# A change to a kernel

A Trainium2 kernel in raw Bass. Each change is traced through the code before it is run; then its result is given, and at the end why.

## The inputs

The reference program's inputs, by name, type and shape:

~~~text
x: float32 [4, 1024, 256]
ctx_1024: float32 [4, 154, 256]
mask_BxSxS2_if1: int32 [4, 1024, 154]
L0_attn_Wd_q_w: float32 [256, 128]
L0_attn_Wd_q_b: float32 [128]
L0_attn_Wu_q_w: float32 [128, 256]
L0_attn_Wu_q_b: float32 [256]
L0_attn_Wq_r_w: float32 [128, 256]
L0_attn_Wq_r_b: float32 [256]
L0_attn_Wk_r_w: float32 [256, 256]
L0_attn_Wk_r_b: float32 [256]
L0_attn_Wd_kv_w: float32 [256, 128]
L0_attn_Wd_kv_b: float32 [128]
L0_attn_Wu_k_w: float32 [128, 256]
L0_attn_Wu_k_b: float32 [256]
L0_attn_Wu_v_w: float32 [128, 256]
L0_attn_Wu_v_b: float32 [256]
L0_attn_Wo_w: float32 [256, 256]
L0_attn_Wo_b: float32 [256]
L0_xattn_W0: float32 [256, 256]
L0_xattn_b0: float32 [256]
L0_xattn_W1: float32 [256, 256]
L0_xattn_b1: float32 [256]
L0_xattn_W2: float32 [256, 256]
L0_xattn_b2: float32 [256]
L0_xattn_W3: float32 [256, 256]
L0_xattn_b3: float32 [256]
L0_ffn_choice_w: float32 [8, 256]
L0_ffn_w1: float32 [8, 256, 512]
L0_ffn_w2: float32 [8, 512, 256]
~~~

## The kernel

This version passes the check below. Parts that the changes do not touch are left out, as marked.

~~~python
from contextlib import ExitStack
import numpy as np
import concourse.bass as bass
from concourse import mybir
F32 = mybir.dt.float32
BF16 = mybir.dt.bfloat16
I32 = mybir.dt.int32
U32 = mybir.dt.uint32
ALU = mybir.AluOpType
ACT = mybir.ActivationFunctionType
AX = mybir.AxisListType
P = 128
B, S, D = 4, 1024, 256
H = 16
HD = D // H
SK = 154
SKR = SK - P
T = S // P
C = D // P
N = 512
HALVES = S // N
LAT = 128
E, F = 8, 512
CAP = S * 2 // E
EPS = 1e-5
TERMS = [(0, 0), (0, 1), (0, 2), (1, 0), (1, 1), (2, 0)]
KQ = HD * len(TERMS)
KM = KQ + 3
MASKED = -float(2 ** 120)
SCALE_SELF = float(1.0 / np.sqrt(np.float32(H + LAT + LAT)))
SCALE_CROSS = float(1.0 / np.sqrt(np.float32(HD)))
G = 2
TILES = G * HALVES
NG = H // G
V32 = 32
# ... lines 36 to 39 left out
FRONT = TURN_IN + TURN_CTX + LATENTS + [("q", "D")] * 8 + [("k", "D")] * 8 + VALUES
# ... lines 41 to 56 left out
FIRST, EACH, LAST = Plan(FRONT), Plan(MID + TURN_IN + TURN_CTX + LATENTS, WOVEN), Plan(MID, BACK)
class Place:
    def __init__(self, plan, b=0):
        self.plan, self.b, self.nth, self.waited = plan, b, plan.nth, {}
    def made(self, upto):
        before = 0 if self.plan is FIRST else self.b * len(EACH.items) + len(FRONT)
        return before + (upto + START)
    def taken(self, engine, upto):
        ahead = 10 ** 6
        before = (0 if self.plan is FIRST
                  else self.b * EACH.taken(engine, ahead) + FIRST.taken(engine, ahead))
        return before + (self.plan.taken(engine, upto) + START)
    def bank(self, idx):
        return (idx - self.plan.start[idx]) % 8
    def piece(self, i):
        name, n = (("q", 4 * (i // 2) + 2 + i % 2) if i < 4 else ("k", 4 * (i // 2 - 2) + 2 + i % 2) if i < 8
                   else ("kx", 0) if i == 8 else ("qx", i - 9))
        return self.nth(name, n)
# ... lines 75 to 93 stand in the diff
        if last <= st - LAG:
# ... lines 95 to 114 stand in the diff
COPIED = 16
BITS = 30
AT_ONCE = 2
TRIES = 2 ** AT_ONCE - 1
TURNS = BITS // AT_ONCE
COLS = 5
UNITS = 2 * B
ORDER_SELF = schedule(SM_SELF // NG, ST_SELF // NG, 12, TURN_SELF)
# ... lines 123 to 130 stand in the diff
SM_ALL, ST_ALL = SM_SELF + SM_CROSS, ST_SELF + ST_CROSS
def decoder_block(nc, a, out):
    ctx = ExitStack()
    with ctx:
        def sb(name, shape, dt=F32):
            return ctx.enter_context(nc.sbuf_tensor(name, shape, dt))
        def sem(name):
            return ctx.enter_context(nc.semaphore(name))
        def dram(name, shape, dt):
            return nc.dram_tensor(name, shape, dt, kind="Internal").ap()
        PS = ctx.enter_context(nc.psum_tensor("banks", [P, 8, N], F32))
        q_parts = dram("q_parts", (3, D, S), BF16)
        k_parts = dram("k_parts", (3, D, S), BF16)
        kx_parts = dram("kx_parts", (P, 3, C, SK), BF16)
# ... lines 145 to 147 left out
        identb = sb("identb", [P, P], BF16)
# ... lines 149 to 165 left out
        wch = sb("wch", [P, C, E])
# ... lines 167 to 169 left out
        oT = sb("oT", [P, NG, N])
        early = oT[:, :, :].rearrange("p g n -> p (g n)")
        mask_i = early[:, 0:T * SK].bitcast(I32).rearrange("p (t k) -> p t k", k=SK)
        xT = sb("xT", [P, C, S])
        cxT = sb("cxT", [P, C, SK])
        maskb = sb("maskb", [P, T, 160], BF16)
        pT = sb("pT", [P, RING_P, N])
        full, rest = pT[:, 4:6, :], pT[:, 6:8, :]
        ctkv = sb("ctkv", [P, S])
        z = sb("z", [P, T, D])
        iota_f = z[:, 0, :]
        part = sb("part", [P, RING, 3, N], BF16)
        qst = sb("qst", [P, H, S], BF16)
        kst = sb("kst", [P, H, S], BF16)
        kxst = sb("kxst", [P, H, 160], BF16)
# ... lines 185 to 192 stand in the diff
        rz = sb("rz", [P, 2, H])
        xb = sb("xb", [P, T, D])
        st6 = sb("st6", [P, T, 6])
        mv = sb("mv", [P, T, 2])
        ve = sb("ve", [P, T])
        rstd = sb("rstd", [P, T])
        lg = sb("lg", [P, T, E])
        lgm = sb("lgm", [P, T])
        lge = sb("lge", [P, T, E])
        lgs = sb("lgs", [P, T])
        prob = sb("prob", [P, T, B * E])
        room_k = kst[:, :, :].rearrange("p h n -> p (h n)").bitcast(F32)
        x = room_k[:, 0:T * D].rearrange("p (t d) -> p t d", d=D)
        xTf = room_k[:, T * D:2 * T * D].rearrange("p (c n) -> p c n", c=C)
        by_cos = room_k[:, 2 * T * D:2 * T * D + C * N].rearrange("p (c n) -> p c n", c=C)
        by_sin = room_k[:, 2 * T * D + C * N:2 * T * D + 2 * C * N].rearrange("p (c n) -> p c n", c=C)
        cx = room_k[:, 3 * T * D:3 * T * D + 2 * D].rearrange("p (t d) -> p t d", d=D)
        ctq = room_k[:, 3 * T * D + 2 * D:3 * T * D + 2 * D + S]
        q_room = qst[:, :, :].rearrange("p h n -> p (h n)").bitcast(F32)
        k_room = kst[:, :, :].rearrange("p h n -> p (h n)").bitcast(F32)
# ... lines 213 to 227 left out
        BE = B * E
# ... lines 229 to 240 left out
        step = tries(vroom((TRIES + 1) * BE))
# ... lines 242 to 290 left out
        s_mask = sem("mask_ready")
# ... lines 292 to 295 left out
        s_p4 = sem("parts_ready")
        s_pw = [sem(f"parts_stored{i}") for i in range(RING)]
        s_ql = [sem(f"q_stack_loaded{i}") for i in range(2)]
        s_kl = [sem(f"k_stack_loaded{i}") for i in range(2)]
        s_kx = sem("kx_stack_loaded")
# ... lines 301 to 306 stand in the diff
        s_st = sem("scores_ready")
        s_ex = sem("exp_ready")
        s_pu = sem("exp_used")
        s_ave = sem("values_taken")
        s_z = sem("stats_ready")
# ... lines 312 to 321 left out
        def wait_apart(eng, *waits):
            values = [v if isinstance(v, int) else eng.to_reg(v) for v in waits[1::2]]
            eng.wait_ge(s_id, 1)
            for semaphore, value in zip(waits[0::2], values):
                eng.wait_ge(semaphore, value)
        from_one = [s_xb, s_item, s_mask, s_p2, s_evd, s_eva, s_x2, s_nt, s_ne, s_gt, s_y, s_si, s_te, s_ye,
                    s_pk, s_pe2] + s_pw + s_nl
        @blk.sync
        def _(sp):
            for semaphore in from_one:
                sp.sem_inc(semaphore, START)
            def load_x(b):
                if not isinstance(b, int):
                    wait_apart(sp, s_pu, (b - 1) * ST_ALL + ST_SELF)
                sp.dma_start(x[:, :, :], ROWS_P(a["x"][bass.ds(b * S, S), :])).then_inc(s_x, 16)
                sp.dma_start(cx[:, 0, :], a["ctx"][bass.ds(b * SK, P), :]).then_inc(s_x, 16)
                sp.dma_start(cx[0:SKR, 1, :], a["ctx"][bass.ds(b * SK + P, SKR), :]).then_inc(s_x, 16)
# ... lines 339 to 367 left out
            def rows_of(parts, c, half):
                rows = parts.rearrange("k (h c d) n -> k c h d n", c=C, d=HD // C)
# ... lines 370 to 374 left out
            def load_minus_max(b, n, g):
                sp.wait_ge(s_ne, b * 2 * NG + n + 1 + START)
                for p in range(3):
                    sp.dma_start(qst[KQ + p:KQ + p + 1, g * G:(g + 1) * G, :],
                                 nmT[p * G:(p + 1) * G, n % 2, :]).then_inc(s_nl[n % 2], 16)
# ... lines 380 to 385 left out
            def store_keys(b):
# ... lines 387 to 390 left out
                sp.dma_start(kst[KQ:KM, :, :].rearrange("p h (a n) -> p (h a) n", n=P),
                             onesb[0:KM - KQ, :].rearrange("p (a n) -> p a n", a=1).to_broadcast(
                                 [KM - KQ, H * T, P])).then_inc(s_on, 16)
# ... lines 394 to 396 left out
                for c in range(C):
                    for t, term in enumerate(TERMS):
                        src = kx_parts[:, term[1], c, :].rearrange("(h d) n -> d h n", d=HD)
                        sp.dma_start(kxst[t * HD:(t + 1) * HD, c * 8:(c + 1) * 8, 0:SK], src).then_inc(s_kx, 16)
# ... lines 401 to 438 left out
            sp.wait_ge(s_pu, B * ST_ALL)
# ... lines 440 to 446 left out
            with sp.Fori(0, E // 2 - 1) as i:
                for half in range(2):
                    wait_apart(sp, s_y, i * UNITS + B * (half + 1) + START)
                    load_expert(i * 2 + 2 + half, half)
            def load_sum(b):
                sp.wait_ge(s_sc[b], E * 32 + COPIED)
# ... lines 453 to 464 left out
            sp.wait_ge(s_x2, B * 16 + START)
        @blk.gpsimd
        def _(pool):
            steps = [0]
            def link(ins):
                steps[0] += 1
                ins.then_inc(s_pool, 1)
                pool.wait_ge(s_pool, steps[0])
# ... lines 473 to 486 left out
            for tile in (V[:, :, :, :], Vx[:, :, :], Vr[:, :, :]):
                link(pool.memset(tile, 0.0))
            link(pool.memset(V[:, :, :, HD:HD + 1], 1.0))
            link(pool.memset(Vx[:, :, HD:HD + 1], 1.0))
            link(pool.memset(Vr[:, :, HD:HD + 1], 1.0))
            link(pool.memset(kxst[:, :, :], 1.0))
            link(pool.memset(kxst[0:KQ, :, SK:160], 0.0))
            pool.memset(maskb[:, :, SK:160], MASKED).then_inc(s_ms, 1)
            def split(b, i0, i1):
                for i in range(i0, i1 + 1):
                    if i < i1:
                        p, r, cols = i % 2, i % RING, C * SK if i == 8 else N
# ... lines 499 to 501 left out
                        pool.tensor_tensor(rest[:, p, 0:cols], full[:, p, 0:cols], part[:, r, 0, 0:cols],
                                           ALU.subtract).then_inc(s_p2, 1)
                    if i > i0:
                        i -= 1
                        p, r, cols = i % 2, i % RING, C * SK if i == 8 else N
# ... lines 507 to 512 stand in the diff
                    pool.wait_ge(s_z, b * 4 + n * 2 + half + 1)
                    pool.tensor_tensor(rstd[:, tiles], ve[:, tiles], mhalf[:, tiles], ALU.pow).then_inc(s_rs, 1)
            def residual(b):
                wait_apart(pool, s_xl, b * 16 + 16)
                pool.tensor_tensor(xb[:, :, :], xb[:, :, :], brow[:, 1:2, :].to_broadcast([P, T, D]),
                                   ALU.add).then_inc(s_xb, 1)
            def mask_bias(b):
                wait_apart(pool, s_mi, b * 16 + 16)
                pool.tensor_scalar(maskb[:, :, 0:SK], mask_i[:, :, :], 0.0, MASKED, ALU.is_equal,
                                   ALU.mult).then_inc(s_mask, 1)
            def batch(b, more):
                rsqrt(b, 0)
                pool.wait_ge(s_ln, b * 2 * T + T)
# ... lines 526 to 531 stand in the diff
                if more:
# ... lines 533 to 542 stand in the diff
            pool.wait_ge(s_x2, B * 16 + START)
            for b in range(B):
                rows = slice(b * S, (b + 1) * S)
                pool.dma_start(acc_rows[rows, :], x2_rows[rows, :]).then_inc(s_sc[b], COPIED)
            for b in range(B):
                pool.wait_ge(s_sc[b], COPIED)
# ... lines 549 to 560 left out
            def experts(i, last):
                for u in range(UNITS):
                    half, b = divmod(u, B)
# ... lines 564 to 566 left out
                    if more:
                        wait_apart(pool, s_gt, i * UNITS + u + 1 + START)
                        gather(b, 1 - half)
                    wait_apart(pool, s_ye, i * UNITS + u + 1 + START, s_sc[b], (i * 2 + half) * 32 + COPIED)
# ... lines 571 to 574 left out
            with pool.Fori(0, E // 2 - 1) as i:
                experts(i, False)
            experts(E // 2 - 1, True)
# ... lines 578 to 580 left out
        def _(act):
            def taken_before(at, idx):
                act.wait_ge(s_item, at.made(idx + 1))
            def copy_item(at, idx, dst, cols=N):
                taken_before(at, idx)
                act.activation(dst, PS[:, at.bank(idx), 0:cols], ACT.Copy).then_inc(s_eva, 1)
            def part1(at, b, i, cols):
                p, r = i % 2, i % RING
                act.wait_ge(s_evd, at.taken("D", at.piece(i) + 1))
                act.wait_ge(s_pw[r], 48 * (b * PIECES_OF[r] + (i // RING)) + START)
                act.activation(part[:, r, 0, 0:cols], full[:, p, 0:cols], ACT.Copy).then_inc(s_p1, 1)
            def part2(b, i, cols):
# ... lines 593 to 618 stand in the diff
                        part1(at, b, i, C * SK if i == 8 else N)
                    if i > i0:
                        part2(b, i - 1, C * SK if i == 9 else N)
            def turned_half(at, name):
                for n in (1, 3):
                    copy_item(at, at.nth(name, n), xT[:, n // 2, (n % 2) * N:(n % 2 + 1) * N])
            def logits_exp(b):
                act.wait_ge(s_ls, b + 1)
                act.activation(lge[:, :, :], lg[:, :, :], ACT.Exp).then_inc(s_le, 1)
            def rest_of_batch(b, more):
                at = Place(EACH if more else LAST, b)
                turned_half(at, "oT")
# ... lines 631 to 646 stand in the diff
            with act.Fori(0, E // 2) as i:
                for u in range(UNITS):
                    k = u % 2
                    act.wait_ge(s_y, i * UNITS + u - 1 + START)
                    for fh in range(2):
                        act.wait_ge(s_h, i * UNITS * 2 + 2 * u + fh + 1)
                        act.activation(hT[k][:, 2 * fh:2 * fh + 2, :].rearrange("p f j -> p (f j)"),
                                       PS[:, 2 + 2 * k + fh, :], ACT.Silu).then_inc(s_si, 1)
            for b in range(B):
                act.wait_ge(s_fb, b + 1)
                for t in range(T // 2, T):
# ... lines 658 to 665 stand in the diff
            def link(ins, how=wait):
                chain["steps"] += 1
                ins.then_inc(s_dve, 1)
                how(dve, s_dve, chain["before"] + chain["steps"])
            def ready(at, idx):
                dve.wait_ge(s_item, at.made(idx + 1))
            def copy_item(at, idx, dst, cols=N):
                ready(at, idx)
                dve.tensor_copy(dst, PS[:, at.bank(idx), 0:cols]).then_inc(s_evd, 1)
            def full_free(b, i):
                dve.wait_ge(s_p2, b * PIECES + max(0, i - 1) + START)
            def roped(at, b, i):
                half, name, c0 = i % 4 // 2, "qk"[i // 4], (2, 6)[i // 4]
                idx = at.nth(name, 4 * half)
                cols = slice(half * N, (half + 1) * N)
                dve.wait_ge(s_evd, at.taken("D", idx))
                for c in range(C):
                    ready(at, idx + c)
                    dve.scalar_tensor_tensor(out=by_cos[:, c, :], in0=PS[:, at.bank(idx + c), :],
                                             scalar=bcol[:, c0 + 2 + c:c0 + 3 + c], in1=cosT[:, cols],
                                             op0=ALU.add, op1=ALU.mult)
                    dve.scalar_tensor_tensor(out=by_sin[:, c, :], in0=PS[:, at.bank(idx + c), :],
# ... lines 688 to 690 left out
                dve.tensor_tensor(by_cos[:, 0, :], by_cos[:, 0, :], by_sin[:, 1, :], ALU.subtract)
                link(dve.tensor_tensor(by_cos[:, 1, :], by_cos[:, 1, :], by_sin[:, 0, :], ALU.add))
                for c in range(C):
                    full_free(b, i + c)
                    ready(at, idx + 2 + c)
                    dve.scalar_tensor_tensor(out=full[:, c, :], in0=PS[:, at.bank(idx + 2 + c), :],
                                             scalar=bcol[:, c0 + c:c0 + c + 1], in1=by_cos[:, c, :],
                                             op0=ALU.add, op1=ALU.add).then_inc(s_evd, 1)
            def attention(b, n0, g0, order, cross):
                sm_group = (SM_CROSS if cross else SM_SELF) // NG
                for what, n in order:
# ... lines 702 to 738 stand in the diff
                        dve.wait_ge(s_xb, b * 2 + 2 + START)
                    else:
                        dve.wait_ge(s_x2, b * 16 + START)
                        dve.wait_ge(s_xb, b * 2 + 1 + START)
                for n in range(n0, n1):
                    idx, (chunk, c) = at.nth(name, n), divmod(n, 4)
                    ready(at, idx)
                    heads = PS[:, at.bank(idx), :].rearrange("p (h a k) -> p a h k", a=HALVES, k=V32)
                    sums = rz[:, n % 2, :].rearrange("p (a h) -> p a h", a=HALVES)
                    link(dve.reciprocal(sums, heads[:, :, :, HD]))
                    for a in range(HALVES):
                        ins = dve.tensor_tensor(
                            z[:, a * 4 + c, chunk * P:(chunk + 1) * P].rearrange("p (h k) -> p h k", k=HD),
                            heads[:, a, :, 0:HD],
                            sums[:, a, :].rearrange("p (h k) -> p h k", k=1).to_broadcast([P, H // 2, HD]), ALU.mult)
                    ins.then_inc(s_evd, 1)
            def residual_sum(at, name, half, meanwhile=None):
                for k in (2 * half, 2 * half + 1):
                    idx = at.nth(name, k)
                    ready(at, idx)
                    dve.tensor_tensor(z[:, 2 * k:2 * k + 2, :],
                                      PS[:, at.bank(idx), :].rearrange("p (t d) -> p t d", t=2),
# ... lines 761 to 766 left out
                link(ins, wait_apart)
# ... lines 768 to 772 left out
            def normalise(b, n, half):
                dve.wait_ge(s_rs, b * 4 + n * 2 + half + 1)
                for t in range(4 * half, 4 * half + 4):
                    dve.tensor_scalar(z[:, t, :], z[:, t, :], mv[:, t, 0:1], rstd[:, t:t + 1],
                                      ALU.subtract, ALU.mult).then_inc(s_ln, 1)
# ... lines 778 to 792 left out
            def values(at, b):
# ... lines 794 to 805 left out
                for c in range(C):
                    ins = dve.tensor_scalar(full[:, 0, c * SK:(c + 1) * SK],
                                            PS[:, at.bank(idx), c * SK:(c + 1) * SK],
# ... lines 809 to 812 left out
                dve.tensor_tensor(Vx[:, :, 0:HD], PS[:, at.bank(idx), 0:D].rearrange("p (h d) -> p h d", d=HD),
# ... lines 814 to 816 left out
                for j in range(TILES):
                    rows = slice(V32 * j, V32 * j + SKR)
                    ins = dve.tensor_tensor(
                        Vr[rows, :, 0:HD],
                        PS[rows, at.bank(idx), 0:D].rearrange("p (g j d) -> p g j d", j=G, d=HD)[:, :, j // HALVES, :],
                        brow[rows, 2, :].rearrange("p (g j d) -> p g j d", j=G, d=HD)[:, :, j // HALVES, :], ALU.add)
# ... lines 823 to 829 stand in the diff
                                  ALU.subtract).then_inc(s_ls, 1)
            def softmax_experts(b):
                wait_apart(dve, s_le, b + 1)
                link(dve.tensor_reduce(lgs[:, :], lge[:, :, :], AX.X, ALU.add))
                link(dve.reciprocal(lgm[:, :], lgs[:, :]))
                link(dve.tensor_tensor(prob[:, :, bass.ds(b * E, E)], lge[:, :, :],
                                       lgm[:, :].rearrange("p (t e) -> p t e", e=1).to_broadcast([P, T, E]),
                                       ALU.mult))
            def rest_of_batch(b, more):
                at = Place(EACH if more else LAST, b)
                chain["before"], chain["steps"] = b * DVE_STEPS + FIRST_STEPS, 0
                heads_out(at, b, "o", 0, T)
                turned_half(at, "oT")
# ... lines 843 to 845 left out
                for half in range(2):
                    copy_item(at, at.nth("x1T", 2 * half), xT[:, 0, half * N:(half + 1) * N])
# ... lines 848 to 905 left out
            dve.wait_ge(s_pu, B * ST_ALL)
# ... lines 907 to 909 left out
            before = made[0]
            with dve.Fori(0, TURNS) as n:
# ... lines 912 to 914 left out
                dve.wait_ge(s_r, n * 3 + before + 1)
# ... lines 916 to 922 left out
                dve.wait_ge(s_r, n * 3 + before + 2)
                dve.tensor_reduce(thr, cand.rearrange("p j n -> p n j"), AX.X, ALU.max).then_inc(s_r, 1)
                dve.wait_ge(s_r, n * 3 + before + 3)
# ... lines 926 to 947 left out
            def choose(n, e, b):
                wait_apart(dve, s_pk, n - 1 + START)
# ... lines 950 to 953 left out
            def take_choice(e, half, link):
                wait_apart(dve, s_pk, (e + 1) * B + START)
                dve.tensor_copy(picked[:, :, :, :].rearrange("p b j c -> p (b j c)"),
                                PS[:, 1, 0:B * 2 * COLS]).then_inc(s_pe2, 1)
                dve.wait_ge(s_pe2, e + 1 + START)
# ... lines 959 to 967 left out
            def turned(n, k):
                dve.wait_ge(s_gt, n + 1 + START)
                dve.tensor_copy(xgT[k].rearrange("p c j -> p (c j)"), PS[:, 0, :]).then_inc(s_te, 1)
            def gated(n, e, b, half):
                wait_apart(dve, s_y, n + 1 + START, s_sc[b], e * 32 + COPIED)
# ... lines 973 to 986 left out
            before = made[0]
            def experts(i, last):
                linked = [0]
                def link_e(ins):
                    linked[0] += 1
                    ins.then_inc(s_r, 1)
                    dve.wait_ge(s_r, i * STEPS + before + linked[0])
# ... lines 994 to 1036 left out
        def _(pe):
            def wait_taken(at, engine, upto):
                count = at.plan.taken(engine, upto)
                if count > at.waited.get(engine, -1):
# ... lines 1041 to 1050 left out
            def turn_tokens(at, name, src, per_tile=None):
                for n in range(4):
                    idx = at.nth(name, n)
                    for k in range(4):
# ... lines 1055 to 1057 left out
                        if k == 0:
                            ps = item(at, idx)
                        ins = pe.transpose(ps[:, k * P:(k + 1) * P], src[:, t, (n // 2) * P:(n // 2 + 1) * P],
                                           ident[:, :])
                    ins.then_inc(s_item, 1)
            def turn_normalised(at, b, name, n):
                for k in range(4):
                    half, chunk = divmod(k, 2)
                    idx = at.nth(name, k)
                    ps = item(at, idx)
                    if chunk == 0:
                        pe.wait_ge(s_ln, (b * 2 + n) * T + 4 * (half + 1))
                    for t in range(4):
                        ins = pe.transpose(ps[:, t * P:(t + 1) * P], z[:, 4 * half + t, chunk * P:(chunk + 1) * P],
                                           ident[:, :])
                    ins.then_inc(s_item, 1)
            def project(at, idx, w, rhs, half, m, cols=N):
                ps = item(at, idx)
                for c in range(C):
                    ins = pe.matmul(ps[:, 0:cols], w[:, c, m * P:(m + 1) * P], rhs[:, c, half * N:half * N + cols],
                                    start=(c == 0), stop=(c == C - 1))
                ins.then_inc(s_item, 1)
            def attention(b, n0, u0, g0, order, cross):
# ... lines 1081 to 1086 stand in the diff
                    elif what == "smax":
                        g, k = divmod(n, sm_group)
                        if k == 0 and g * G % 8 == 0:
                            if cross:
                                pe.wait_ge(s_mask, b + 1 + START)
                                pe.wait_ge(s_ql[g * G // 8], b * 192 + 192)
                                pe.wait_ge(s_kx, b * 192 + 192)
# ... lines 1094 to 1121 stand in the diff
                    elif what == "st":
                        g, k = divmod(n, per)
                        head, half = g * G + k % TILES // HALVES, k % HALVES
                        cols = slice(half * N, (half + 1) * N)
                        if k == 0:
                            if not cross and g == 0:
# ... lines 1128 to 1138 stand in the diff
                                            qst[0:KM, head, cols], start=True, stop=True)
                        elif k < TILES:
                            for t in range(4):
                                pe.matmul(ps[:, t * P:(t + 1) * P], maskb[:, 4 * half + t, 0:P], identb[:, :],
                                          start=(t == 0), stop=False, skip_group_check=True)
                            ins = pe.matmul(ps, kxst[0:KM, head, 0:P], qst[0:KM, head, cols],
                                            start=False, stop=True, skip_group_check=True)
                        else:
# ... lines 1147 to 1153 stand in the diff
                                              tile_position=(0, V32 * j))
                                ins = pe.matmul(rows, kxst[0:KM, head, P:P + V32], qst[0:KM, head, cols],
                                                start=False, stop=True, skip_group_check=True,
                                                tile_position=(0, V32 * j))
                        ins.then_inc(s_st, 1)
                    else:
                        g, k = divmod(n, per)
# ... lines 1161 to 1169 stand in the diff
                                            start=(kc == 0), stop=(kc == T - 1), tile_position=(0, V32 * j),
                                            skip_group_check=True)
                        elif k < TILES:
                            ins = pe.matmul(av[V32 * k:V32 * (k + 1), :], Vx[:, g * G + k // HALVES, :], pT[:, n % RING_P, :],
                                            start=True, stop=False, tile_position=(0, V32 * k),
                                            skip_group_check=True)
                        else:
                            for j in range(TILES):
                                rows = slice(V32 * j, V32 * j + SKR)
                                ins = pe.matmul(av[V32 * j:V32 * (j + 1), :], Vr[rows, g, :], pT[rows, n % RING_P, :],
                                                start=False, stop=True, skip_group_check=True,
                                                tile_position=(V32 * j, V32 * j))
                        ins.then_inc(s_pu, 1)
            def close_stage(b, cross):
                pe.wait_ge(s_smu, b * SM_ALL + (SM_ALL if cross else SM_SELF))
                pe.wait_ge(s_ex, b * ST_ALL + (ST_ALL if cross else ST_SELF))
                pe.wait_ge(s_ave, b * 2 * NG + (2 if cross else 1) * NG)
                pe.wait_ge(s_ne, b * 2 * NG + (2 if cross else 1) * NG + START)
            def o_tiles(at, name, n0, n1):
                for n in range(n0, n1):
                    idx, (chunk, c) = at.nth(name, n), divmod(n, 4)
                    ps = item(at, idx)
# ... lines 1192 to 1198 left out
            def output(at, t_name, y_name, w):
                taken_upto(at, at.nth(t_name, 3) + 1)
                for k in range(4):
                    idx = at.nth(y_name, k)
                    ps = item(at, idx)
# ... lines 1204 to 1211 left out
            def turn_ctx(at):
                ps = item(at, at.nth("ctxT"))
# ... lines 1214 to 1237 left out
            def values(at):
                for k in range(4):
                    ps = item(at, at.nth("v", k))
                    for t in (2 * k, 2 * k + 1):
                        ins = pe.matmul(ps[:, (t % 2) * D:(t % 2 + 1) * D], ctkv[:, t * P:(t + 1) * P], wuv[:, :],
                                        start=True, stop=True)
                    ins.then_inc(s_item, 1)
                ps = item(at, at.nth("kx"))
                taken_upto(at, at.nth("ctxT") + 1)
                for m in range(C):
                    for c in range(C):
                        ins = pe.matmul(ps[:, m * SK:(m + 1) * SK], w1x[:, c, m * P:(m + 1) * P], cxT[:, c, :],
                                        start=(c == 0), stop=(c == C - 1))
                ins.then_inc(s_item, 1)
                ps = item(at, at.nth("vx"))
                for c in range(C):
                    ins = pe.matmul(ps[:, 0:D], cxT[:, c, 0:P], w2x[:, c, :], start=(c == 0), stop=(c == C - 1))
                ins.then_inc(s_item, 1)
                ps = item(at, at.nth("vxr"))
                for j in range(TILES):
                    for c in range(C):
                        ins = pe.matmul(ps[V32 * j:V32 * j + SKR, 0:D], cxT[:, c, P:SK], w2x[:, c, :],
                                        start=(c == 0), stop=(c == C - 1), tile_position=(0, V32 * j),
                                        skip_group_check=True)
# ... lines 1262 to 1268 stand in the diff
            def self_attention(at, b, order):
                taken_upto(at, len(at.plan.items))
                attention(b, 0, 0, 0, order, False)
                close_stage(b, False)
            def rest_of_batch(b, more):
                at = Place(EACH if more else LAST, b)
                o_tiles(at, "o", 0, T)
                turn_heads(at, "o", "oT")
                output(at, "oT", "y", wo)
                turn_normalised(at, b, "x1T", 0)
                for i in range(4):
                    if i < 2:
                        taken_upto(at, at.nth("x1T", 2 * i + 1) + 1)
                    project(at, at.nth("qx", i), w0, xT, i % 2, i // 2)
# ... lines 1283 to 1287 left out
                attention(b, SM_SELF, ST_SELF, NG, ORDER_CROSS, True)
# ... lines 1289 to 1328 left out
            def prefix(src):
                for t in range(T):
                    ps = PS[:, 1, t * BE:(t + 1) * BE]
# ... lines 1332 to 1346 left out
            def pick(n, e, b):
                wait_apart(pe, s_oh, n + 1)
                if b == 0:
                    pe.wait_ge(s_pe2, e + START)
# ... lines 1351 to 1357 left out
            def turn_rows(n, e, b):
                pe.wait_ge(s_g[b], e * 32 + 32)
                pe.wait_ge(s_te, n + START)
# ... lines 1361 to 1365 left out
            def hidden(n, turn, u, first_unit=False):
                k, half = u % 2, u // B
                if u % B == 0:
                    pe.wait_ge(s_we[half], turn * 32 + 32)
                pe.wait_ge(s_te, n + 1 + START)
                if not first_unit:
                    pe.wait_ge(s_si, (n - 1) * 2 + START)
# ... lines 1373 to 1379 left out
            def expert_out(i, u):
                k, half = u % 2, u // B
                pe.wait_ge(s_si, i * UNITS * 2 + 2 * u + 2 + START)
                pe.wait_ge(s_ye, i * UNITS + u - 1 + START)
# ... lines 1384 to 1408 left out
def host_arrays(i):
# ... lines 1410 to 1413 left out
    order = np.concatenate([np.arange(0, D, 2), np.arange(1, D, 2)])
# ... lines 1415 to 1447 left out
~~~

## The check

Each version is built for the chip and then run in the instruction-level simulator with its race detector on. The run must end, and the outputs must be finite and agree with the reference within bounds. A version can fail by a data race, a semaphore race, a deadlock, NaN or inf, wrong values, a read of memory that it has not written, or a refusal by the build. The simulator fills memory that was never written with NaN and refuses most reads of bytes that still belong to an earlier tile.

## Change 1, to the kernel above

~~~diff
--- before.py
+++ after.py
@@ -75,19 +75,23 @@
 PIECES = 13
 RING = 4
 PIECES_OF = [len(range(i, PIECES, RING)) for i in range(RING)]
-SM_SELF, SM_CROSS = H * T * HALVES, H * 3
+SM_SELF, SM_CROSS = H * T, H * 2
 ST_SELF, ST_CROSS = NG * HALVES * T * G, NG * (TILES + 1)
-LAG = 2
+LAG = 3
+EMPTIED = 5
 RING_P = 8
+AV_BANK = 7
+def burst_end(av, st_group):
+    return av + min(TILES, st_group - av % st_group) - 1
 def schedule(sm_group, st_group, lead, turn):
-    order, av = [], 0
-    total = NG * st_group + sm_group + lead
-    for k in range(total):
-        if k < NG * sm_group:
-            order.append(("smax", k))
-        if k >= sm_group + turn and (k - turn) % sm_group == 0 and (k - turn) // sm_group <= NG:
-            order.append(("turn", (k - turn) // sm_group - 1))
-        st = k - sm_group - lead
+    order, av, sm = [], 0, 0
+    for k in range((NG + 1) * st_group + lead):
+        while sm < NG * sm_group and sm * st_group < (k + 1) * sm_group:
+            order.append(("smax", sm))
+            sm += 1
+        if k >= st_group + turn and (k - turn) % st_group == 0 and (k - turn) // st_group <= NG:
+            order.append(("turn", (k - turn) // st_group - 1))
+        st = k - st_group - lead
         if st >= 0:
             order.append(("st", st))
         last = burst_end(av, st_group)
@@ -95,20 +99,18 @@
             order += [("av", n) for n in range(av, last + 1)]
             av = last + 1
     return order + [("av", n) for n in range(av, NG * st_group)]
-def burst_end(av, st_group):
-    return av + min(TILES, st_group - av % st_group) - 1
 def score_banks(order):
     last_max = max(n for n, (what, _) in enumerate(order) if what == "smax")
-    banks, before, free = [], [], [3, 4]
-    had = {}
+    held, free = {}, [4, 5, 6]
+    banks, before = {}, {}
     for n, (what, unit) in enumerate(order):
-        if what == "st":
-            if n > last_max and len(free) == 2:
-                free = [0, 1, 2] + free
-            banks.append(free.pop(0))
-            free.append(banks[-1])
-            before.append(had.get(banks[-1]))
-            had[banks[-1]] = unit
+        if what in ("st", "turn"):
+            if n > last_max and len(free) == 3:
+                free = [0, 1, 2, 3] + free
+            bank = free.pop(0)
+            free.append(bank)
+            banks[what, unit], before[what, unit] = bank, held.get(bank)
+            held[bank] = (what, unit)
     return banks, before
 TURN_SELF, TURN_CROSS = 3, 4
 START = 2
@@ -123,8 +125,8 @@
 ORDER_NEXT = []
 for step in ORDER_SELF:
     ORDER_NEXT.append(step)
-    if step[0] == "smax" and step[1] % 3 == 2 and step[1] < 3 * T:
-        ORDER_NEXT.append(("logits", step[1] // 3))
+    if step[0] == "smax" and step[1] % 2 == 1 and step[1] < 2 * T:
+        ORDER_NEXT.append(("logits", step[1] // 2))
 ORDER_CROSS = schedule(SM_CROSS // NG, ST_CROSS // NG, 18, TURN_CROSS)
 BANKS_SELF, BEFORE_SELF = score_banks(ORDER_SELF)
 BANKS_CROSS, BEFORE_CROSS = score_banks(ORDER_CROSS)
@@ -185,8 +187,7 @@
         V = sb("V", [P, T, H, V32])
         Vx = sb("Vx", [P, H, V32])
         Vr = sb("Vr", [P, NG, V32])
-        mh = sb("mh", [P, 2, T, G, HALVES])
-        nmf = sb("nmf", [P, T, G])
+        nmf = sb("nmf", [P, 2, G, T])
         nmr = sb("nmr", [P, T, G])
         nmp = sb("nmp", [P, 2, T, 3 * G], BF16)
         nmT = sb("nmT", [3 * G, 2, S], BF16)
@@ -301,6 +302,7 @@
         s_sm = sem("max_scores_ready")
         s_smu = sem("max_scores_used")
         s_nm = sem("minus_max_ready")
+        s_np = sem("minus_max_split_step")
         s_nt = sem("minus_max_turned")
         s_ne = sem("minus_max_rows_ready")
         s_nl = [sem(f"minus_max_loaded{i}") for i in range(2)]
@@ -507,6 +509,21 @@
                         pool.wait_ge(s_p3, b * PIECES + i + 1)
                         pool.tensor_tensor(part[:, r, 2, 0:cols], rest[:, p, 0:cols], part[:, r, 1, 0:cols],
                                            ALU.subtract).then_inc(s_p4, 1)
+            def split_max(b, n0, g0, sm_group):
+                for g in range(NG):
+                    m = g0 + g
+                    p, steps = m % 2, (b * 2 * NG + m) * 3
+                    minus = nmf[:, p, :, :].rearrange("p g t -> p t g")
+                    wait_apart(pool, s_smu, b * SM_ALL + n0 + (g + 1) * sm_group,
+                               s_nt, b * 2 * NG + max(0, m - 1) + START)
+                    pool.tensor_copy(nmp[:, p, :, 0:G], minus).then_inc(s_np, 1)
+                    pool.wait_ge(s_np, steps + 1)
+                    pool.tensor_tensor(nmr[:, :, :], minus, nmp[:, p, :, 0:G], ALU.subtract).then_inc(s_np, 1)
+                    wait_apart(pool, s_np, steps + 2)
+                    pool.tensor_copy(nmp[:, p, :, G:2 * G], nmr[:, :, :]).then_inc(s_np, 1)
+                    pool.wait_ge(s_np, steps + 3)
+                    pool.tensor_tensor(nmp[:, p, :, 2 * G:3 * G], nmr[:, :, :], nmp[:, p, :, G:2 * G],
+                                       ALU.subtract).then_inc(s_nm, 1)
             def rsqrt(b, n):
                 for half in range(2):
                     tiles = slice(half * T // 2, (half + 1) * T // 2)
@@ -526,6 +543,7 @@
                 pool.tensor_tensor(xb[:, :, :], z[:, :, :], brow[:, 3:4, :].to_broadcast([P, T, D]),
                                    ALU.add).then_inc(s_xb, 1)
                 split(b, 9, 13)
+                split_max(b, SM_SELF, NG, SM_CROSS // NG)
                 if more:
                     split(b + 1, 0, 8)
                 rsqrt(b, 1)
@@ -533,10 +551,12 @@
                     split(b + 1, 8, 9)
                     mask_bias(b + 1)
                     residual(b + 1)
+                    split_max(b + 1, 0, 0, SM_SELF // NG)
             pool.wait_ge(s_wb, 160)
             split(0, 0, 9)
             mask_bias(0)
             residual(0)
+            split_max(0, 0, 0, SM_SELF // NG)
             with pool.Fori(0, B - 1) as b:
                 batch(b, True)
             batch(B - 1, False)
@@ -593,26 +613,32 @@
                 p = i % 2
                 act.wait_ge(s_p2, b * PIECES + i + 1 + START)
                 act.activation(part[:, i % RING, 1, 0:cols], rest[:, p, 0:cols], ACT.Copy).then_inc(s_p3, 1)
-            def attention(b, n0, units, scale):
+            def attention(b, n0, g0, units, order, banks, scale):
                 per = units // NG
-                banks = BANKS_CROSS if n0 else BANKS_SELF
-                for n in range(units + LAG + 1):
-                    if n < units:
+                def empty(m):
+                    k = m // per
+                    act.wait_ge(s_pu, b * ST_ALL + n0 + m + 1)
+                    if n0 == 0 and k == 0:
+                        act.wait_ge(s_mask, b + 1 + START)
+                    act.activation(oT[:, k, :], PS[:, AV_BANK, :], ACT.Copy).then_inc(s_ave, 1)
+                for what, n in order:
+                    if what == "st":
                         act.wait_ge(s_st, b * ST_ALL + n0 + n + 1)
                         if n == 4:
                             act.wait_ge(s_p4, b * PIECES + (PIECES if n0 else 9))
                         if n0 + n >= RING_P:
                             act.wait_ge(s_pu, b * ST_ALL + n0 + n - RING_P + 1)
-                        act.activation(pT[:, n % RING_P, :], PS[:, banks[n], :], ACT.Exp,
+                        act.activation(pT[:, n % RING_P, :], PS[:, banks[what, n], :], ACT.Exp,
                                        scale=scale).then_inc(s_ex, 1)
-                    m = n - LAG - 1
-                    if m >= 0 and m % per == per - 1:
-                        k = m // per
-                        act.wait_ge(s_pu, b * ST_ALL + n0 + m + 1)
-                        if n0 == 0 and k == 0:
-                            act.wait_ge(s_mask, b + 1 + START)
-                        act.activation(oT[:, k, :], PS[:, 5 + k % 2, :],
-                                       ACT.Copy).then_inc(s_ave, 1)
+                        if n >= EMPTIED and (n - EMPTIED) % per == per - 1:
+                            empty(n - EMPTIED)
+                    elif what == "turn":
+                        m = g0 + n
+                        act.wait_ge(s_nt, b * 2 * NG + m + 1 + START)
+                        act.wait_ge(s_nl[m % 2], 48 * (b * NG + m // 2) + START)
+                        act.activation(nmT[:, m % 2, :], PS[0:3 * G, banks[what, n], :].bitcast(BF16),
+                                       ACT.Copy).then_inc(s_ne, 1)
+                empty(units - 1)
             def parts(at, b, i0, i1):
                 for i in range(i0, i1 + 1):
                     if i < i1:
@@ -631,16 +657,16 @@
                 for half in range(2):
                     copy_item(at, at.nth("x1T", 2 * half + 1), xT[:, 1, half * N:(half + 1) * N])
                 parts(at, b, 9, 13)
-                attention(b, ST_SELF, ST_CROSS, SCALE_CROSS)
+                attention(b, ST_SELF, NG, ST_CROSS, ORDER_CROSS, BANKS_CROSS, SCALE_CROSS)
                 if more:
                     parts(at, b + 1, 0, 8)
                 if more:
                     parts(at, b + 1, 8, 9)
                 logits_exp(b)
                 if more:
-                    attention(b + 1, 0, ST_SELF, SCALE_SELF)
+                    attention(b + 1, 0, 0, ST_SELF, ORDER_SELF, BANKS_SELF, SCALE_SELF)
             parts(Place(FIRST), 0, 0, 9)
-            attention(0, 0, ST_SELF, SCALE_SELF)
+            attention(0, 0, 0, ST_SELF, ORDER_SELF, BANKS_SELF, SCALE_SELF)
             with act.Fori(0, B - 1) as b:
                 rest_of_batch(b, True)
             rest_of_batch(B - 1, False)
@@ -658,8 +684,8 @@
                     ins = act.activation(fin[b][:, t, :], fin[b][:, t, :], ACT.Identity,
                                          bias=fshift[:, b, t:t + 1], scale=frstd[:, b, t:t + 1])
                 ins.then_inc(s_fl, 1)
-        FIRST_STEPS = 4 + NG * 4
-        DVE_STEPS = FIRST_STEPS + NG * 3 + 2 * (T + 4) + 4
+        FIRST_STEPS = 4
+        DVE_STEPS = FIRST_STEPS + 2 * (T + 4) + 4
         @blk.vector
         def _(dve):
             chain = {"before": 0, "steps": 0}
@@ -702,37 +728,23 @@
                     if what == "logits" and n == T - 1:
                         shift_logits(b - 1)
                     if what == "smax":
-                        if order is ORDER_NEXT and n == sm_group - 1:
+                        if order is ORDER_NEXT and n == sm_group + 3:
                             softmax_experts(b - 1)
+                        g, k = divmod(n, sm_group)
+                        m = g0 + g
+                        if k == 0 and not (m < 2 and order is ORDER_SELF):
+                            dve.wait_ge(s_nm, b * 2 * NG + m - 1)
                         dve.wait_ge(s_sm, b * SM_ALL + n0 + n + 1)
-                        g, k = divmod(n, sm_group)
+                        scores = PS[:, 2 * (n % 2):2 * (n % 2) + 2, :]
                         if cross:
-                            j, t0, nt = k // 3, 3 * (k % 3), min(3, T - 3 * (k % 3))
-                            dve.tensor_reduce(nmf[:, t0:t0 + nt, j:j + 1],
-                                              PS[:, n % 3, 0:nt * SK].rearrange("p (t k) -> p t k", k=SK),
+                            j, u = divmod(k, 2)
+                            dve.tensor_reduce(nmf[:, m % 2, j, 4 * u:4 * u + 4].rearrange("p (a t) -> p a t", a=2),
+                                              scores[:, :, 0:2 * SK].rearrange("p a (t k) -> p a t k", k=SK),
                                               AX.X, ALU.max, negate=True).then_inc(s_smu, 1)
                         else:
-                            j, t, half = k // (T * HALVES), k // HALVES % T, k % HALVES
-                            dve.tensor_reduce(mh[:, 0, t, j, half:half + 1], PS[:, n % 3, :],
-                                              AX.X, ALU.max).then_inc(s_smu, 1)
-                        if k == sm_group - 1:
-                            p = (g0 + g) % 2
-                            dve.wait_ge(s_smu, b * SM_ALL + n0 + n + 1)
-                            if not cross:
-                                link(dve.tensor_reduce(nmf[:, :, :], mh[:, 0, :, :, :], AX.X, ALU.max,
-                                                          negate=True))
-                            dve.wait_ge(s_nt, b * 2 * NG + max(0, g0 + g - 1) + START)
-                            link(dve.tensor_copy(nmp[:, p, :, 0:G], nmf[:, :, :]))
-                            link(dve.tensor_tensor(nmr[:, :, :], nmf[:, :, :], nmp[:, p, :, 0:G],
-                                                      ALU.subtract))
-                            link(dve.tensor_copy(nmp[:, p, :, G:2 * G], nmr[:, :, :]))
-                            dve.tensor_tensor(nmp[:, p, :, 2 * G:3 * G], nmr[:, :, :], nmp[:, p, :, G:2 * G],
-                                              ALU.subtract).then_inc(s_nm, 1)
-                    elif what == "turn":
-                        dve.wait_ge(s_nt, b * 2 * NG + g0 + n + 1 + START)
-                        m = g0 + n
-                        dve.wait_ge(s_nl[m % 2], 48 * (b * NG + m // 2) + START)
-                        dve.tensor_copy(nmT[:, m % 2, :], PS[0:3 * G, 7, :].bitcast(BF16)).then_inc(s_ne, 1)
+                            j, t = divmod(k, T)
+                            dve.tensor_reduce(nmf[:, m % 2, j, t:t + 1], scores.rearrange("p a n -> p (a n)"),
+                                              AX.X, ALU.max, negate=True).then_inc(s_smu, 1)
             def heads_out(at, b, name, n0, n1):
                 if n0 == 0:
                     if name == "ox":
@@ -823,7 +835,7 @@
                 ins.then_inc(s_evd, 1)
             def shift_logits(b):
                 wait_apart(dve, s_lo, b + 1)
-                lgp = PS[:, 6, 0:T * E].rearrange("p (t e) -> p t e", e=E)
+                lgp = PS[:, AV_BANK, 0:T * E].rearrange("p (t e) -> p t e", e=E)
                 link(dve.tensor_reduce(lgm[:, :], lgp, AX.X, ALU.max))
                 dve.tensor_tensor(lg[:, :, :], lgp,
                                   lgm[:, :].rearrange("p (t e) -> p t e", e=1).to_broadcast([P, T, E]),
@@ -1081,6 +1093,14 @@
                 sm_group = (SM_CROSS if cross else SM_SELF) // NG
                 per = (ST_CROSS if cross else ST_SELF) // NG
                 banks, before = (BANKS_CROSS, BEFORE_CROSS) if cross else (BANKS_SELF, BEFORE_SELF)
+                def bank_free(what, n):
+                    if before[what, n] is None:
+                        if banks[what, n] < 4:
+                            pe.wait_ge(s_smu, b * SM_ALL + n0 + (SM_CROSS if cross else SM_SELF))
+                    elif before[what, n][0] == "st":
+                        pe.wait_ge(s_ex, b * ST_ALL + u0 + before[what, n][1] + 1)
+                    else:
+                        pe.wait_ge(s_ne, b * 2 * NG + g0 + before[what, n][1] + 1 + START)
                 for what, n in order:
                     if what == "logits":
                         logits(n, b - 1)
@@ -1094,28 +1114,30 @@
                             else:
                                 pe.wait_ge(s_ql[g * G // 8], b * 192 + 96)
                                 pe.wait_ge(s_kl[g * G // 8], b * 96 + 96)
-                        if n >= 3:
-                            pe.wait_ge(s_smu, b * SM_ALL + n0 + n - 2)
-                        ps = PS[:, n % 3, :]
+                        if n >= 2:
+                            pe.wait_ge(s_smu, b * SM_ALL + n0 + n - 1)
+                        pair = PS[:, 2 * (n % 2):2 * (n % 2) + 2, :]
                         if cross:
-                            h, t0 = g * G + k // 3, 3 * (k % 3)
-                            nt = min(3, T - t0)
-                            pe.matmul(ps[:, 0:nt * SK], identb[:, :], maskb[:, t0:t0 + nt, 0:SK],
-                                      start=True, stop=False, skip_group_check=True)
-                            for t in range(t0, t0 + nt):
-                                ins = pe.matmul(ps[:, (t - t0) * SK:(t - t0 + 1) * SK],
-                                                qst[0:KQ, h, t * P:(t + 1) * P], kxst[0:KQ, h, 0:SK],
-                                                start=False, stop=(t == t0 + nt - 1), skip_group_check=True)
+                            h, u = g * G + k // 2, k % 2
+                            for a in range(2):
+                                t0, ps = 4 * u + 2 * a, pair[:, a, :]
+                                pe.matmul(ps[:, 0:2 * SK], identb[:, :], maskb[:, t0:t0 + 2, 0:SK],
+                                          start=True, stop=False, skip_group_check=True)
+                                for t in range(t0, t0 + 2):
+                                    ins = pe.matmul(ps[:, (t - t0) * SK:(t - t0 + 1) * SK],
+                                                    qst[0:KQ, h, t * P:(t + 1) * P], kxst[0:KQ, h, 0:SK],
+                                                    start=False, stop=(t == t0 + 1), skip_group_check=True)
                         else:
-                            h, t, half = g * G + k // (T * HALVES), k // HALVES % T, k % HALVES
-                            ins = pe.matmul(ps, qst[0:KQ, h, t * P:(t + 1) * P],
-                                            kst[0:KQ, h, half * N:(half + 1) * N], start=True, stop=True)
+                            h, t = g * G + k // T, k % T
+                            for half in range(HALVES):
+                                ins = pe.matmul(pair[:, half, :], qst[0:KQ, h, t * P:(t + 1) * P],
+                                                kst[0:KQ, h, half * N:(half + 1) * N], start=True, stop=True)
                         ins.then_inc(s_sm, 1)
                     elif what == "turn":
                         m = g0 + n
                         pe.wait_ge(s_nm, b * 2 * NG + m + 1)
-                        pe.wait_ge(s_ne, b * 2 * NG + m + START)
-                        rows = PS[0:3 * G, 7, :].bitcast(BF16)
+                        bank_free(what, n)
+                        rows = PS[0:3 * G, banks[what, n], :].bitcast(BF16)
                         for t in range(T):
                             ins = pe.transpose(rows[:, t * P:(t + 1) * P], nmp[:, m % 2, t, :], identb[:, :])
                         ins.then_inc(s_nt, 1)
@@ -1128,11 +1150,9 @@
                                 pe.wait_ge(s_on, b * 16 + 16)
                             m = g0 + g
                             pe.wait_ge(s_nl[m % 2], 48 * (b * NG + m // 2 + 1) + START)
-                        if before[n] is not None:
-                            pe.wait_ge(s_ex, b * ST_ALL + u0 + before[n] + 1)
-                        elif banks[n] < 3:
-                            pe.wait_ge(s_smu, b * SM_ALL + n0 + (SM_CROSS if cross else SM_SELF))
-                        ps = PS[:, banks[n], :]
+                        bank_free(what, n)
+                        bank = banks[what, n]
+                        ps = PS[:, bank, :]
                         if not cross:
                             kc = k // TILES
                             ins = pe.matmul(ps, kst[0:KM, head, kc * P:(kc + 1) * P],
@@ -1147,7 +1167,7 @@
                             for j in range(TILES):
                                 head, half = g * G + j // HALVES, j % HALVES
                                 cols = slice(half * N, (half + 1) * N)
-                                rows = PS[V32 * j:V32 * (j + 1), banks[n], :]
+                                rows = PS[V32 * j:V32 * (j + 1), bank, :]
                                 for t in range(4):
                                     pe.matmul(rows[:, t * P:(t + 1) * P], maskb[:, 4 * half + t, P:P + V32],
                                               identb[:, :], start=(t == 0), stop=False, skip_group_check=True,
@@ -1161,9 +1181,9 @@
                         if k % TILES == 0:
                             made = b * ST_ALL + u0 + burst_end(n, per) + 1
                             (wait_apart if cross and k == TILES else wait)(pe, s_ex, made)
-                        if k == 0 and g >= 2:
-                            pe.wait_ge(s_ave, b * 2 * NG + (NG if cross else 0) + g - 1)
-                        av = PS[:, 5 + g % 2, :]
+                        if k == 0 and g >= 1:
+                            pe.wait_ge(s_ave, b * 2 * NG + (NG if cross else 0) + g)
+                        av = PS[:, AV_BANK, :]
                         if not cross:
                             kc, j = divmod(k, TILES)
                             ins = pe.matmul(av[V32 * j:V32 * (j + 1), :], V[:, kc, g * G + j // HALVES, :], pT[:, n % RING_P, :],
@@ -1262,7 +1282,7 @@
                 ins.then_inc(s_item, 1)
             def logits(t, b):
                 for c in range(C):
-                    ins = pe.matmul(PS[:, 6, t * E:(t + 1) * E], xT[:, c, t * P:(t + 1) * P], wch[:, c, :],
+                    ins = pe.matmul(PS[:, AV_BANK, t * E:(t + 1) * E], xT[:, c, t * P:(t + 1) * P], wch[:, c, :],
                                     start=(c == 0), stop=(c == C - 1))
                 if t == T - 1:
                     ins.then_inc(s_lo, 1)
~~~

### Trace

1. Hunks in order.
 - Constants: `SM_SELF, SM_CROSS` become 128 and 32, `LAG` 3, `EMPTIED` 5, `AV_BANK` 7. `schedule` is paced by `st_group`; `burst_end` moves up.
 - `score_banks`: turns share banks with scores, starting from 4, 5, 6.
 - `ORDER_NEXT`: logits follow odd maxima.
 - SBUF: `mh` is gone, `nmf` becomes [P,2,G,T]; semaphore `s_np` is new.
 - Pool: `split_max` and its calls.
 - ACT: `attention` follows `order`, copies turns to `nmT`, and empties bank 7.
 - DVE: step constants shrink, maxima cover two banks, the split and the turn copy leave, and `shift_logits` reads bank 7.
 - PE: `bank_free`, pairs 0-1 and 2-3, av in bank 7, logits in bank 7.

2. Schedule, self (groups 16 and 32, lead 12, turn 3). k runs 0 to 299. A maximum is emitted when `sm * 32 < (k + 1) * 16`, one per two k; number 15 at k=30, number 127 at k=254. Turn 0 is at k=35, turn 7 at 259. `st = k - 44` gives 0 to 255. Cross (4, 5, 18, 4): k 0 to 62, the last maximum of group g at k=5g+3, turn g at 5g+9, st 0 at 23, st 39 at 62. All units appear, and each turn follows its maxima and precedes its scores.

3. Can ACT, PE and the pT ring lock? Self: av 0..3 follow st 6, then 4..7 follow st 10. st 10's bank needs about exp 7, and exp 10 needs av 2, already issued. Group end: av 28..31 follow st 34. ACT calls `empty(31)` after exp 36, since (36-5)%32 = 31. av 32 follows st 38 and waits `s_ave` for one emptying; st 36 is issued before that av. No cycle.
 Cross: av 0..3 after st 6, av 4 after st 7, av 5..8 after st 11. `empty(4)` comes after exp 9, which needs st 9 and av 1. Also free. The final emptyings: self calls at n=36, 68, ..., 228, which is seven, plus `empty(units - 1)`; cross at 9, ..., 39, seven plus one. Eight each, matching `close_stage`.

4. Bank 7 holds one group at a time now. `if k == 0 and g >= 1:` waits `s_ave` for g emptyings, and `empty` waits `s_pu` for the whole group. So PE writes and the ACT read do not overlap. Between stages `close_stage` waits for all emptyings.

5. Logits in bank 7 against av 0: could av 0 overwrite before `shift_logits` reads? Maximum 15 precedes logits 7 in DVE order, so the `s_nm` chain of group 0 does not cover the read. PE issues maxima up to 25 before av 0 (k=50), and number 25 waits `s_smu` for 24 units. DVE issues number 19 only after `softmax_experts`, whose wait on `s_le` depends on ACT's exp, which waited `s_ls`, raised by the last reader of `lgp`. Unit 23 follows it. That orders the read before av 0 by semaphores. ACT's `logits_exp(b)` comes before its `attention(b + 1, ...)`, so the DVE wait is met.

6. Banks 4 to 6 and 0 to 3. A holder that is a score is awaited on `s_ex`; a turn is awaited on `s_ne` at its own index plus one plus START. Banks 0-3 enter `free` only for `n > last_max`, and their first use waits all `s_smu`. Maximum n waits `s_smu` for n-1 units, thus unit n-2 of the same pair is read. The first two maxima of a later stage have no such wait; `close_stage` has awaited `s_ex`, `s_ne`, `s_ave`, `s_smu`, and self starts after `taken_upto(at, len(at.plan.items))`. For cross, lines 1283 to 1287 are left out, though the `s_ql` wait stands behind the q pieces.

7. Maxima shapes. Self: `scores` [P,2,512] becomes [P,1024], one output column per t; PE uses `h, t = g * G + k // T, k % T`, DVE the same split. Cross: per unit four token tiles, t0 = 4u + 2a, and the output view (a t) is 4u to 4u+3; 2*154 = 308 columns fit a bank. Only the negated maximum is kept, as the removed two-step form produced.

8. `nmf` reuse. DVE at k=0 of group m waits `s_nm` for m-1 splits, so m-2 is finished. m=2 in batch 0 waits 1; m=0 of batch 1 waits 15, which covers m=14; only the first two groups of `ORDER_SELF` skip. `s_nm` comes from the fourth Pool step, after steps 1 and 2, which read `nmf`, have been awaited on `s_np`.

9. Pool split. Values per group: steps+1, +2, +3 with (b*16+m)*3, three increments per group, so the counts agree. Cores work on their own partitions, and every read-after-write has a wait; the Trainium skill's GPSIMD page warns about cross-core reads only, and none occur. `nmr` of group m+1 is written after `s_np` confirms a later Pool instruction than group m's last read; each core runs its shares in turn. `nmp[:, p]` waits `s_nt` for m-1 turns, so turn m-2 has read it. The operands are all SBUF, as GpSimd requires.

10. `nmT`: ACT waits `s_nl[m % 2]` at 48*(b*8 + m//2) + 2, so the load of m-2 has landed. SP waits `s_ne`, now raised by ACT only, plus START. The source is [6,512] fp32 viewed as 1024 bf16, equal to T*P; ACT may read any dtype in PSUM.

11. Link counts: the removed links were four per self group and three per cross group; constants drop NG*4 and NG*3. Remaining: 4 of `roped`, 24, and 1+3 of the logits, matching `FIRST_STEPS + 2 * (T + 4) + 4`.

12. Does Pool's place create a cycle? For batch b+1 the self splits come after `mask_bias(b + 1)` and `residual(b + 1)`, which wait `s_mi` and `s_xl`. If SP issued those loads after a `load_minus_max` of that stage, SP would wait `s_ne`, which now depends on Pool: a hang. Lines 401 to 438 are left out. ACT's first emptying already needed `s_mask`, which suggests the mask load is early; for `s_xl` the printed code shows no order either way. The cross splits sit between `split(b, 9, 13)` and `split(b + 1, 0, 8)`; ACT does its cross attention before those parts too, so that place adds no cycle.

13. In-stage turn waits: Pool split 2 needs turn 0, at k=35 in self and 9 in cross, each before group 2's first maximum on PE (64 and 10). DVE group 2 needs split 0 only. No loop forms.

14. Space: `mh` freed 256 bytes per partition and `nmf` grew by 64. The closing batch's logits call is left out; its bank is changed on both sides through `AV_BANK`.

15. Weighing: no printed line fails. The riskiest new access is av group 0 overwriting the logits in bank 7, closed by `softmax_experts` waiting `s_le` at maximum 19 and PE's `s_smu` wait. The residual doubt is a hang through the unseen SP order in step 12. The forecast is that the version passes.

Verdict before the run: it passes the check (chance of passing: 76 in 100).

### Result

The version passed the check. It also gave the right result on a Trainium2 chip.

## Why change 1 passed

A near version deadlocked:

~~~text
DeadlockException: Deadlock detected!
simulate(): machine quiescent with 11 timeline(s) still parked — deadlock:
  Core 0: DVE waits for ACT, ACT waits for DVE.
  The program has branches, so an instruction said to be still to come may never run.
  Core 0: DVE is stuck at I-6114 (TensorReduce, kernel.py:845): logits_exp (Sem180) is 0 and must be >= 1. ACT I-3222 (Activation, kernel.py:653) would add 1, but ACT is stuck at it; 1 more instruction would add to it.
[cut]
~~~

From that version to this one:

~~~diff
--- before.py
+++ after.py
@@ -515,10 +515,10 @@
                     p, steps = m % 2, (b * 2 * NG + m) * 3
                     minus = nmf[:, p, :, :].rearrange("p g t -> p t g")
-                    pool.wait_ge(s_smu, b * SM_ALL + n0 + (g + 1) * sm_group)
-                    pool.wait_ge(s_nt, b * 2 * NG + max(0, m - 1) + START)
+                    wait_apart(pool, s_smu, b * SM_ALL + n0 + (g + 1) * sm_group,
+                               s_nt, b * 2 * NG + max(0, m - 1) + START)
                     pool.tensor_copy(nmp[:, p, :, 0:G], minus).then_inc(s_np, 1)
                     pool.wait_ge(s_np, steps + 1)
                     pool.tensor_tensor(nmr[:, :, :], minus, nmp[:, p, :, 0:G], ALU.subtract).then_inc(s_np, 1)
-                    pool.wait_ge(s_np, steps + 2)
+                    wait_apart(pool, s_np, steps + 2)
                     pool.tensor_copy(nmp[:, p, :, G:2 * G], nmr[:, :, :]).then_inc(s_np, 1)
                     pool.wait_ge(s_np, steps + 3)
@@ -729,5 +729,5 @@
                         shift_logits(b - 1)
                     if what == "smax":
-                        if order is ORDER_NEXT and n == sm_group - 1:
+                        if order is ORDER_NEXT and n == sm_group + 3:
                             softmax_experts(b - 1)
                         g, k = divmod(n, sm_group)
~~~

The easiest break is the order of the logits inside the next batch's maxima. `SM_SELF` is now 128, so `sm_group` is 16. `ORDER_NEXT` puts logits 7 after maximum 15: `step[1] % 2 == 1`, 15 // 2 = 7. There the vector engine runs `shift_logits(b - 1)`, whose last instruction raises `s_ls`. The scalar engine's `logits_exp` waits for `s_ls` and raises `s_le`, which `softmax_experts` awaits.

The line that keeps this right is `if order is ORDER_NEXT and n == sm_group + 3:`. It calls `softmax_experts` at maximum 19, after logits 7.

The near version had `n == sm_group - 1`, which is 15. The call stands at the head of maximum 15's step, before logits 7. So DVE waited at I-6114 for `logits_exp` to reach 1, while ACT was stuck at I-3222, the one increment the message names; it counts one more without naming it. The message says ACT waits for DVE but does not print ACT's semaphore; by the code it is likely `s_ls`.

In the kernel before the change, the same `sm_group - 1` was 31 and logits 7 came after maximum 23, so the order held there.

The deciding rule is in the Trainium skill's PSUM page: the queues of VectorE and ScalarE are strict FIFO, so a wait placed ahead of the instruction on the same engine that indirectly satisfies it never ends.

The trace in hindsight. Step 5 decided it. It placed logits 7 after maximum 15 and `softmax_experts` ahead of number 19. It then noted that ACT's exp waits for `s_ls` and runs before ACT's next attention, "so the DVE wait is met". Its emphasis was the overwriting of bank 7, but that chain also excludes the near version's deadlock, which the step did not name as a risk.



Step 12 left the loads for `s_mi` and `s_xl` open because SP's lines are left out; the result settles that no hang arises there. The left-out lines in step 6, the 24 links of step 11 and the closing logits call of step 14 also rested on code not printed. The pass covers the runs made, in the simulator and on the chip.

To carry over. When a change shortens a group whose length places a call in an interleaved order, recompute where that call and the step that feeds its wait fall, and check that on the waiting engine the feeding step comes first.
